# A change to a kernel

A Trainium2 kernel in Tile for eight cores. Each change is traced through the code before it is run; then its result is given, and at the end why.

## The inputs

From the reference program:

~~~python
kernel_name = 'mk_hybrid_d1_jaxref_r8_93badb'
~~~

The reference program's inputs, by name, type and shape, before any split over the cores:

~~~text
L0_attn_a_x: bfloat16 [4, 1024, 128]
L0_attn_a_Wqkv: bfloat16 [384, 128]
L0_attn_a_bqkv: bfloat16 [384]
L0_attn_a_Wo: bfloat16 [128, 128]
L0_attn_a_bo: bfloat16 [128]
L0_attn_b_W_in: bfloat16 [2, 512, 128]
L0_attn_b_conv_w: bfloat16 [2, 256, 4]
L0_attn_b_conv_b: bfloat16 [2, 256]
L0_attn_b_W_x: bfloat16 [2, 40, 256]
L0_attn_b_W_dt: bfloat16 [2, 256, 8]
L0_attn_b_b_dt: bfloat16 [2, 256]
L0_attn_b_A_log: bfloat16 [2, 256, 16]
L0_attn_b_D: bfloat16 [2, 256]
L0_attn_b_W_out: bfloat16 [2, 128, 256]
L0_ffn_gate_weight: bfloat16 [8, 128]
L0_ffn_shared_gate_up: bfloat16 [1876, 128]
L0_ffn_shared_down: bfloat16 [128, 938]
L0_ffn_experts_gate_up: bfloat16 [8, 1876, 128]
L0_ffn_experts_down: bfloat16 [8, 128, 938]
~~~

## The kernel

This version passes the check below. Parts that the changes do not touch are left out, as marked.

~~~python
import contextlib
import numpy as np
import ml_dtypes
import concourse.bass as bass
import concourse.tile as tile
from concourse import mybir
from concourse.libnrt import (
    PhysicalAddress,
    get_dma_mask_from_physical,
    logical_to_physical_core_id,
)
BF = mybir.dt.bfloat16
F32 = mybir.dt.float32
I32 = mybir.dt.int32
AF = mybir.ActivationFunctionType
ALU = mybir.AluOpType
AX = mybir.AxisListType
ET = mybir.EngineType
GROUPS = [list(range(8))]
ALL3 = ("core_a", "core_b", "hbm")
D = 128
I = 938
LAG = 3
CAP = 112
EPS = 1e-5
def input_shard_spec():
    return {
        "L0_attn_a_x": (("core_a", "core_b"), None, None),
        "L0_attn_b_W_dt": (None, "hbm", None),
        "L0_attn_b_b_dt": (None, "hbm"),
        "L0_attn_b_A_log": (None, "hbm", None),
        "L0_attn_b_D": (None, "hbm"),
        "L0_ffn_experts_gate_up": (ALL3, None, None),
        "L0_ffn_experts_down": (ALL3, None, None),
    }
def bc(ap, axis, n):
    a = ap.unsqueeze(axis)
    shape = list(a.shape)
    shape[axis] = n
    return a.to_broadcast(shape)
CB = {}
CF = {}
def _tables():
    b, f = [], []
    def add(dst, lst, name, arr):
        arr = np.asarray(arr, np.float32).reshape(128, -1)
        o = sum(a.shape[1] for a in lst)
        dst[name] = (o, o + arr.shape[1])
        lst.append(arr)
    p = np.arange(128)
    add(CB, b, "ident", np.eye(128))
    add(CB, b, "tri", (p[:, None] < p[None, :]))
    add(CB, b, "ones", np.ones((128, 128)))
    e = np.zeros((128, 248))
    e[p, 120 + p % 8] = 1.0
    add(CB, b, "esel", e)
    add(CB, b, "iota", np.tile(np.arange(CAP) - 256.0, (128, 1)))
    add(CB, b, "grp", (p[:, None] // 8 == np.arange(16)[None, :]))
    add(CB, b, "mod", (p[:, None] % 8 == np.arange(8)[None, :]))
    m = np.full((128, 64), -1e30)
    for r in range(128):
        m[r, r % 32 + 1 : r % 32 + 33] = 0.0
    m0 = m.copy()
    m0[:, :32] = -1e30
    add(CB, b, "mask", m)
    add(CF, f, "identf", np.eye(128))
    add(CF, f, "hm", (p[:, None] // 8 == np.arange(16)[None, :]))
    add(CF, f, "slot", p[:, None] - 256.0)
    tb = np.concatenate(b, 1).astype(ml_dtypes.bfloat16)
    tf = np.concatenate(f, 1).astype(np.float32)
    mk = np.stack([m0, m], 1).astype(ml_dtypes.bfloat16)
    return tb, tf, mk
def kernel(tc, ins, outs):
# ... lines 74 to 82 left out
    with es:
        P1 = es.enter_context(tc.sbuf_pool(name="persist", bufs=1))
        WK = es.enter_context(tc.sbuf_pool(name="work", bufs=2))
        PS = es.enter_context(tc.psum_pool(name="psum", bufs=2))
        def sb(shape, dt, name):
            return P1.tile(shape, dt, name=name)
        def bank(tag, shape, dt=F32, bufs=None):
            n = {"s": 2, "w": 2, "t": 1, "o": 1, "m": 2}[tag]
            return PS.tile(shape, dt, name="ps_" + tag, tag=tag, bufs=n)
# ... lines 92 to 94 left out
        def big():
            return WK.tile([128, 4096], BF, name="big", tag="big", bufs=4)
# ... lines 97 to 102 left out
        def load_ffn(eng, wn, dn, gu, dw):
            eng.dma_start(
                out=wn[0:42, 7:16:8, :], in_=gu.rearrange("(k r) d -> r k d", k=2)[896:I]
            )
            for k in range(2):
                eng.dma_start(
                    out=wn[:, 8 * k : 8 * k + 7, :],
                    in_=gu[I * k : I * k + 896, :].rearrange("(p c) d -> p c d", p=128),
                )
            eng.dma_start(out=dn[:, 0:I], in_=dw)
# ... lines 113 to 115 left out
        def load_x(k):
            nc.sync.dma_start(
                out=xb[k][:], in_=x_in[0, bass.ds(hb * 256 + 512 * k, 256), :].rearrange("(q p) d -> p q d", p=128)
            )
            nc.sync.dma_start(out=xh[k][:, 0, :], in_=x_in[0, bass.ds(hb * 224 if k == 0 else hb * 256 + 480, 32), :])
        xr = [sb([128, 2, D], BF, f"xr{k}") for k in range(2)]
        def load_xr(k):
            nc.sync.dma_start(
                out=xr[k][:], in_=x_in[0, bass.ds(hb * 256 + 512 * k, 256), :].rearrange("(p q) d -> p q d", q=2)
            )
# ... lines 126 to 145 left out
        W = ins["L0_attn_b_W_in"]
# ... lines 147 to 171 left out
        def cb(name):
            return cbt[:, CB[name][0] : CB[name][1]]
        def cf(name):
            return cft[:, CF[name][0] : CF[name][1]]
        ident, tri, ones, esel, iota = cb("ident"), cb("tri"), cb("ones"), cb("esel"), cb("iota")
        identf, hm, slot = cf("identf"), cf("hm"), cf("slot")
        mine = big()[:, 0:3072]
# ... lines 179 to 191 left out
        def transpose_ffn(wn, dn, dst, engs):
            for part in range(3):
                ps = bank("m", [128, 8, 128], BF)
                for c in range(8):
                    src = wn[:, 8 * part + c, :] if part < 2 else dn[:, c:896:7] if c < 7 else dn[:, 896:1024]
                    nc.tensor.transpose(ps[:, c, :], src, ident)
                o = dst[:, 1024 * part : 1024 * part + 1024]
                s = ps[:].rearrange("p c d -> p (c d)")
                if engs[part] == "v":
                    nc.vector.tensor_copy(o, s)
                else:
                    nc.scalar.copy(o, s)
# ... lines 204 to 235 left out
        def gate_weights():
            gateT_ = sb([128, 8], F32, "gateT")
            ps = bank("m", [128, 8, 128], BF)
            nc.tensor.transpose(ps[:, 0, 0:8], gate_n[:], ident[0:8, 0:8])
            nc.vector.tensor_copy(gateT_[:], ps[:, 0, 0:8])
            return gateT_
        def mamba_weights():
# ... lines 243 to 252 left out
            def layer(l):
# ... lines 254 to 270 left out
                for h in range(2):
                    for b in range(2):
                        nc.vector.tensor_copy(wbc[:, h, b], bc(ps[:, 3 + h, 8 + 16 * b : 24 + 16 * b], 2, 8))
                wdtT = sb([8, 128], BF, f"wdtT{l}")
                nc.vector.tensor_copy(wdtT[:], ps[0:8, 5, :])
# ... lines 276 to 289 left out
        def layernorm(x, P, n, o, split=False):
            st = WK.tile([128, 2, 6], F32, name="ln_st", bufs=3)
            mv = WK.tile([128, 2, 2], F32, name="ln_mv", bufs=3)
            rs = WK.tile([128, 2], F32, name="ln_rs", bufs=3)
            for i in range(n):
                nc.vector.bn_stats(st[:P, i, :], x[:P, i, :])
                nc.vector.bn_aggr(mv[:P, i, :], st[:P, i, :])
            marks["ln"] = nc.vector.tensor_scalar_add(rs[:P, 0:n], mv[:P, 0:n, 1], EPS).ins
            pw = nc.gpsimd.tensor_tensor(rs[:P, 0:n], rs[:P, 0:n], nhalf[:P, 0:n], ALU.pow)
            def normalize():
                for i in range(n):
                    nc.vector.tensor_scalar(o[:P, i, :], x[:P, i, :], mv[:P, i, 0:1], rs[:P, i : i + 1], ALU.subtract, ALU.mult)
            if split:
                return normalize
            normalize()
            return pw
        x1 = [sb([128, 2, D], F32, f"x1_{k}") for k in range(2)]
        xn_all = []
        for k in range(2):
            xn = WK.tile([128, 2, D], BF, name="a_xn")
            xnh = WK.tile([128, 1, D], BF, name="a_xnh")
            pw = layernorm(xb[k], 128, 2, xn)
            if k == 0:
                pw0 = layernorm(xh[k], 32, 1, xnh)
                with tc.issue_after(pw0.ins):
                    inc = cc.remote_dma_broadcast_einops(wall[:], mine, remote_sem=cc.sems[0], repeat="R p f -> S p R f")
                cc.wait_inc(cc.sems[0], inc, acquire=[wall[:]])
            else:
                pw = layernorm(xh[k], 32, 1, xnh)
            xn_all.append((xn, xnh))
        sel = sb([128, 16, 128], BF, "sel")
        vws = [
            WK.tile([128, 4, 512], BF, name="b_hs", bufs=3)[:].rearrange("p a t -> p (a t)")[:, 0:1152].rearrange(
                "p (s g a d) -> p s g a d", s=8, g=8, a=2
            )
            for _ in range(2)
        ]
        with tc.issue_after(pw.ins):
            for vw in vws:
                nc.gpsimd.memset(vw, 0.0)
                nc.gpsimd.memset(vw[0:64, :, :, 0, 8:9], 1.0)
                nc.gpsimd.memset(vw[64:128, :, :, 1, 8:9], 1.0)
            for g in range(16):
                nc.gpsimd.tensor_copy(sel[:, g, :].rearrange("p (n j) -> p n j", n=16), bc(ident[:, 8 * g : 8 * g + 8], 1, 16))
        def scale_taps(l):
            o = WK.tile([128, 4, 512], BF, name="b_hs", bufs=3)[:, 0:2, :].rearrange("p h (k d) -> p h k d", k=4)
            for h in range(2):
                nc.gpsimd.tensor_tensor(o[:, h], bc(win[:, l, h, :], 1, 4), bc(cwb[:, l, h, :], 2, 128), ALU.mult)
            return o.rearrange("p h k d -> p (h k) d")
        scaled0 = scale_taps(0)
        al = sb([128, 2, 16, 8], BF, "al")
        for l in range(2):
            nc.gpsimd.tensor_tensor(al[:, l], bc(alog[:, l, :], 2, 8), bc(cb("mod"), 1, 16), ALU.mult)
        anchors = []
        def attention(k):
            xn, xnh = xn_all[k]
            xnT = WK.tile([128, 288], BF, name="a_xnT")
            tp = bank("w", [128, 8, 128], BF)
            for q in range(2):
                nc.tensor.transpose(tp[:, q, :], xn[:, q, :], ident)
            nc.tensor.transpose(tp[:, 2, 0:32], xnh[0:32, 0, :], ident[0:32, 0:32])
            nc.vector.tensor_copy(xnT[:, 32:288], tp[:, 0:2, :].rearrange("p q d -> p (q d)"))
            nc.vector.tensor_copy(xnT[:, 0:32], tp[:, 2, 0:32])
            qps = bank("m", [128, 512])
            nc.tensor.matmul(qps[:, 0:256], lhsT=wqkvT[:, 0, :], rhs=xnT[:, 32:288], start=True, stop=True)
            qT = WK.tile([128, 256], BF, name="a_qT")
            nc.scalar.activation(qT[:], qps[:, 0:256], AF.Identity, bias=bqs[:], scale=8.0 ** -0.5)
            kps = bank("m", [128, 512])
            nc.tensor.matmul(kps[:, 0:288], lhsT=wqkvT[:, 1, :], rhs=xnT[:], start=True, stop=True)
            kT = WK.tile([128, 288], BF, name="a_kT")
            nc.scalar.activation(kT[:], kps[:, 0:288], AF.Identity, bias=bqkv[:, 1:2])
            yield
            qm = big()[:].rearrange("p (c s h i) -> p c s h i", c=4, s=8, h=4)
            for h in range(16):
                qp, h4, a = h // 8, (h // 2) % 4, h % 2
                qd = qm[:, 2 * qp + a, :, h4, :]
                qs = qT[:].rearrange("p (s i) -> p s i", s=8)
                if h4 == 3 or (h4 == 2 and qp):
                    nc.scalar.activation(qd, qs, AF.Copy, scale=hm[:, h : h + 1])
                else:
                    nc.vector.tensor_scalar_mul(qd, qs, hm[:, h : h + 1])
            for s4 in range(2):
                vps = bank("m", [128, 4, 128])
                for s in range(4):
                    s0 = 32 * (4 * s4 + s)
                    for a in range(2):
                        nc.tensor.matmul(
                            vps[64 * a : 64 * a + 64, s, :], lhsT=xnT[:, s0 : s0 + 64], rhs=wqkvT[:, 2, :], start=True, stop=True
                        )
                v5 = vps[:].rearrange("p s (g a d) -> p s g a d", g=8, a=2)
                o = vws[k][:, 4 * s4 : 4 * s4 + 4]
                cp = nc.vector.tensor_copy if s4 else nc.scalar.copy
                for a in range(2):
                    cp(o[64 * a : 64 * a + 64, :, :, a, 0:8], v5[64 * a : 64 * a + 64, :, :, a, :])
            yield
            for t in range(2):
                yps = bank("o", [128, 8, 2, 9])
                for b in range(2):
                    sp = 2 * t + b
                    S = bank("s", [128, 2, 4, 64])
                    if k == 0 and sp == 0:
                        nc.tensor.matmul(S[:, 0], lhsT=ident, rhs=bc(mask2[:, 0, :], 1, 4), start=True, stop=False, skip_group_check=True)
                        nc.tensor.matmul(
                            S[:, 1], lhsT=ident, rhs=bc(cb("mask"), 1, 4), start=False, stop=False, skip_group_check=True
                        )
                    else:
                        nc.tensor.matmul(
                            S[:].rearrange("p s q k -> p (s q) k"), lhsT=ident, rhs=bc(cb("mask"), 1, 8), start=True, stop=False, skip_group_check=True
                        )
                    for s in range(2):
                        sg = 2 * sp + s
                        for qd in range(4):
                            nc.tensor.matmul(
                                S[:, s, qd, :],
                                lhsT=qm[:, qd, sg, :, :].rearrange("p h i -> p (h i)"),
                                rhs=kT[:, 32 * sg : 32 * sg + 64],
                                start=False,
                                stop=(s == 1 and qd == 3),
                                skip_group_check=True,
                            )
                    nmx = WK.tile([128, 8], BF, name="a_mx", bufs=3)
                    Sv = S[:].rearrange("p s q k -> p (s q) k")
                    nc.vector.tensor_reduce(nmx[:], Sv, AX.X, ALU.max, negate=True)
                    nc.tensor.matmul(Sv, lhsT=ident, rhs=bc(nmx[:], 2, 64), start=False, stop=True, skip_group_check=True)
                    pb = WK.tile([128, 512], BF, name="c1")[:].rearrange("p (a b) -> p a b", a=4)
                    nc.scalar.activation(pb.rearrange("p a b -> p (a b)"), S[:].rearrange("p s q k -> p (s q k)"), AF.Exp)
                    tp = bank("w", [128, 8, 128], BF)
                    for j in range(4):
                        nc.tensor.transpose(tp[:, j, :], pb[:, j, :], ident)
                    pT = WK.tile([128, 512], BF, name="c2")[:].rearrange("p (a b) -> p a b", a=4)
                    ex = nc.scalar.copy(pT, tp[:, 0:4, :])
                    for s in range(2):
                        sg = 2 * sp + s
                        pr = 32 * (sg % 4)
                        for qp in range(2):
                            for h4 in range(4):
                                nc.tensor.matmul(
                                    yps[pr : pr + 32, 4 * qp + h4, :, :],
                                    lhsT=pT[:, 2 * s + qp, 32 * h4 : 32 * h4 + 32],
                                    rhs=vws[k][:, sg, 4 * qp + h4, :, :],
                                    start=True,
                                    stop=True,
                                )
                    yield
                rc = WK.tile([128, 16], F32, name="a_rc")
                y9 = yps[:].rearrange("p g a e -> p (g a) e")
                nc.vector.reciprocal(rc[:], y9[:, :, 8])
                yn = WK.tile([128, 16, 8], BF, name="a_yn")
                nc.vector.tensor_tensor(yn[:], y9[:, :, 0:8], bc(rc[:], 2, 8), ALU.mult)
                tp = bank("w", [128, 8, 128], BF)
                nc.tensor.transpose(tp[:, 0, :], yn[:].rearrange("p h d -> p (h d)"), ident)
                yT = WK.tile([128, 128], BF, name="a_yT")
                nc.vector.tensor_scalar_add(yT[:], tp[:, 0, :], bqkv[:, 2:3])
                ops = bank("m", [128, 2, 128])
                rows = slice(64 * t, 64 * t + 64)
                yq = yT[:].rearrange("c (p q) -> c q p", q=2)
                for q in range(2):
                    nc.tensor.matmul(ops[rows, q, :], lhsT=yq[:, q, :], rhs=wqkvT[:, 3, :], start=True, stop=False)
                    mm = nc.tensor.matmul(ops[rows, q, :], lhsT=ones[0:1, 0:64], rhs=bo_row[:], start=False, stop=True)
                last = nc.vector.tensor_add(x1[k][rows, :, :], ops[rows, :, :], xr[k][rows, :, :])
                anchors[0:] = [last.ins, mm.ins, ex.ins]
                yield
        less = sb([128, 1], F32, "less")
        nc.gpsimd.memset(less[:], -1.0)
        idle = sb([128, 1], BF, "idle")
        def moe(xin, xout, both, k, table=True, lag=2, deep=False, late=False):
            xn = WK.tile([128, 2, D], F32, name="m_xn", bufs=1)
            normalize = layernorm(xin, 128, 2, xn, split=True)
            yield
            normalize()
            yield
            tpf = bank("t", [128, 2, 128])
            for q in range(2):
                nc.tensor.transpose(tpf[:, q, :], xn[:, q, :], identf)
            yield
            xTf = WK.tile([128, 256], F32, name="m_xTf", bufs=1)
            nc.vector.tensor_copy(xTf[:], tpf[:].rearrange("p q d -> p (q d)"))
            xT = both["xT"][:, k, :]
            nc.scalar.copy(xT, tpf[:].rearrange("p q d -> p (q d)"))
            xnb = WK.tile([128, 2, D], BF, name="m_xnb", bufs=1)
            nc.scalar.copy(xnb[:], xn[:])
            yield
            lg = bank("t", [128, 2, 8])
            for q in range(2):
                nc.tensor.matmul(lg[:, q, :], lhsT=xTf[:, 128 * q : 128 * q + 128], rhs=gateT[:], start=True, stop=True)
            yield
            t8 = WK.tile([128, 2, 8], F32, name="m_t8")
            for q in range(2):
                nc.vector.max(t8[:, q, :], lg[:, q, :])
            mk = WK.tile([128, 2, 8], BF, name="m_mk")
            nc.vector.tensor_tensor(mk[:], lg[:], bc(t8[:, :, 1], 2, 8), ALU.is_ge)
            ex = WK.tile([128, 2, 8], F32, name="m_ex")
            nc.vector.tensor_tensor(ex[:], lg[:], bc(t8[:, :, 0], 2, 8), ALU.subtract)
            if table:
                nc.scalar.activation(ex[:], ex[:], AF.Exp)
                nc.scalar.activation(idle[:], ex[:, 0, 0:1], AF.Silu)
            else:
                v = WK.tile([128, 2, 8], F32, name="m_v")
                nc.scalar.activation(v[:], ex[:], AF.Silu, bias=less[:])
                nc.vector.scalar_tensor_tensor(ex[:], ex[:], -1.0, v[:], ALU.add, ALU.subtract)
                nc.vector.reciprocal(ex[:], ex[:])
                nc.vector.tensor_mul(ex[:], ex[:], v[:])
            yield
            pos = bank("t", [128, 3, 8])
            nc.tensor.matmul(pos[:, 0, :], lhsT=tri, rhs=mk[:, 0, :], start=True, stop=True)
            nc.tensor.matmul(pos[:, 1, :], lhsT=ones, rhs=mk[:, 0, :], start=True, stop=False)
            nc.tensor.matmul(pos[:, 1, :], lhsT=tri, rhs=mk[:, 1, :], start=False, stop=True)
            nc.tensor.matmul(pos[0:1, 2, :], lhsT=ones[:, 0:1], rhs=mk[:, 0, :], start=True, stop=False)
            nc.tensor.matmul(pos[0:1, 2, :], lhsT=ones[:, 0:1], rhs=mk[:, 1, :], start=False, stop=True)
            yield
            pm = both["pm"][:, 2 * k : 2 * k + 2, :]
            nc.vector.scalar_tensor_tensor(pm, pos[:, 0:2, :], -256.0, mk[:], ALU.add, ALU.mult)
            nc.vector.tensor_reduce(both["count"][:, k : k + 1], pos[0:1, 2, :], AX.X, ALU.max)
            cw = both["cw"][:, 2 * k : 2 * k + 2, :]
            def weights():
                zs = WK.tile([128, 2], F32, name="m_zs")
                nc.vector.tensor_reduce(zs[:], ex[:], AX.X, ALU.add)
                exm = WK.tile([128, 2, 8], F32, name="m_exm")
                nc.vector.tensor_mul(exm[:], ex[:], mk[:])
                den = WK.tile([128, 2], F32, name="m_den")
                nc.vector.tensor_reduce(den[:], exm[:], AX.X, ALU.add)
                nc.vector.scalar_tensor_tensor(den[:], zs[:], 1e-8, den[:], ALU.mult, ALU.add)
                nc.vector.reciprocal(den[:], den[:])
                nc.vector.tensor_tensor(cw, exm[:], bc(den[:], 2, 8), ALU.mult)
            if not late:
                weights()
            yield
            pT = bank("t", [8, 256])
            for q in range(2):
                nc.tensor.transpose(pT[:, 128 * q : 128 * q + 128], pm[:, q, :], identf)
            yield
            pTs = WK.tile([8, 256], BF, name="m_pT")
            nc.scalar.copy(pTs[:], pT[:])
            pd = tc.dram_tile([8, 256], BF, name="dram_pos")
            nc.sync.dma_start(out=pd, in_=pTs[:])
            pbc = WK.tile([128, 8, 256], BF, name="m_pbc", bufs=2)
            nc.sync.dma_start(out=pbc[0:CAP], in_=bc(pd, 0, CAP))
            G = WK.tile([128, 2, 8, CAP], BF, name="m_G", bufs=1)
            for e in range(8):
                for q in range(2):
                    nc.vector.tensor_scalar(G[:, q, e, :], iota, pm[:, q, e : e + 1], None, ALU.is_equal)
            if late:
                weights()
            yield
            xg = WK.tile([128, 8, CAP], BF, name="m_xg", bufs=2)
            for e4 in range(2):
                gp = bank("t", [128, 4, CAP])
                for j in range(4):
                    for q in range(2):
                        nc.tensor.matmul(
                            gp[:, j, :], lhsT=xnb[:, q, :], rhs=G[:, q, 4 * e4 + j, :], start=(q == 0), stop=(q == 1)
                        )
                nc.scalar.copy(xg[:, 4 * e4 : 4 * e4 + 4, :], gp[:])
                yield
            cp = bank("t", [128, 8])
            cs = WK.tile([128, 8], F32, name="m_cs")
            S = pbc
            def extras(i):
                if i == 3:
                    for e in range(8):
                        for q in range(2):
                            nc.tensor.matmul(
                                cp[0:CAP, e : e + 1], lhsT=G[:, q, e, :], rhs=cw[:, q, e : e + 1], start=(q == 0), stop=(q == 1)
                            )
                if i == 5:
                    nc.vector.tensor_copy(cs[0:CAP], cp[0:CAP])
                if i == 11:
                    nc.vector.tensor_scalar(S[0:CAP], pbc[0:CAP], slot[0:CAP], None, ALU.is_equal)
            ys = WK.tile([128, 8, 128], BF, name="m_ys", bufs=2)
            yps = {}
            def down(e, c4, h):
                Wt = wall[:, e, :]
                if e % 4 == 0 and c4 == 0:
                    yps[0] = bank("o", [128, 4, 128])
                yp = yps[0]
                for j in range(4):
                    c = 4 * c4 + j
                    nc.tensor.matmul(
                        yp[0:CAP, e % 4, :],
                        lhsT=h[:, j, :],
                        rhs=Wt[:, 2048 + 128 * c : 2176 + 128 * c],
                        start=(e % 4 == 0 and c == 0),
                        stop=(e % 4 == 3 and c == 7),
                        skip_group_check=True,
                    )
                if e % 4 == 3 and c4 == 1:
                    nc.vector.tensor_tensor(
                        ys[0:CAP, e - 3 : e + 1, :], yp[0:CAP], bc(cs[0:CAP, e - 3 : e + 1], 2, 128), ALU.mult
                    )
            queue = []
            def later(f, *a):
                queue.append((f, a))
                if len(queue) > lag:
                    f, a = queue.pop(0)
                    f(*a)
            for e in range(8):
                Wt = wall[:, e, :]
                for c4 in range(2):
                    third = deep and (2 * e + c4) % 3 == 2
                    g = bank("m" if third else "s", [128, 4, CAP])
                    u = bank("m" if third else "w", [128, 4, CAP])
                    for j in range(4):
                        c = 4 * c4 + j
                        nc.tensor.matmul(g[:, j, :], lhsT=Wt[:, 128 * c : 128 * c + 128], rhs=xg[:, e, :], start=True, stop=True)
                    for j in range(4):
                        c = 4 * c4 + j
                        nc.tensor.matmul(
                            u[:, j, :], lhsT=Wt[:, 1024 + 128 * c : 1152 + 128 * c], rhs=xg[:, e, :], start=True, stop=True
                        )
                    sg = WK.tile([128, 4, CAP], BF, name="m_sg", bufs=2)
                    nc.scalar.activation(sg[:], g[:], AF.Silu)
                    h = WK.tile([128, 4, CAP], BF, name="m_h", bufs=2)
                    nc.vector.tensor_mul(h[:], u[:], sg[:])
                    later(down, e, c4, h)
                    extras(2 * e + c4)
                    yield
            def down_shared(c2, h):
                if c2 == 0:
                    yps[1] = bank("o", [128, 2, 128])
                op = yps[1]
                for j in range(2):
                    c = 2 * c2 + j
                    for q in range(2):
                        nc.tensor.matmul(
                            op[:, q, :],
                            lhsT=h[:, j, 128 * q : 128 * q + 128],
                            rhs=wsh[:, 2048 + 128 * c : 2176 + 128 * c],
                            start=(c == 0 and q == 0),
                            stop=False,
                            skip_group_check=True,
                        )
            for c2 in range(4):
                g = bank("s", [128, 2, 256])
                u = bank("w", [128, 2, 256])
                for j in range(2):
                    c = 2 * c2 + j
                    nc.tensor.matmul(g[:, j, :], lhsT=wsh[:, 128 * c : 128 * c + 128], rhs=xT, start=True, stop=True)
                for j in range(2):
                    c = 2 * c2 + j
                    nc.tensor.matmul(u[:, j, :], lhsT=wsh[:, 1024 + 128 * c : 1152 + 128 * c], rhs=xT, start=True, stop=True)
                sg = WK.tile([128, 512], BF, name="c1")[:].rearrange("p (a b) -> p a b", a=2)
                nc.scalar.activation(sg, g[:], AF.Silu)
                h = WK.tile([128, 512], BF, name="c2")[:].rearrange("p (a b) -> p a b", a=2)
                nc.vector.tensor_mul(h, u[:], sg)
                later(down_shared, c2, h)
                yield
            while queue:
                f, a = queue.pop(0)
                f(*a)
            op = yps[1]
            for e in range(8):
                for q in range(2):
                    nc.tensor.matmul(
                        op[:, q, :],
                        lhsT=S[0:CAP, e, 128 * q : 128 * q + 128],
                        rhs=ys[0:CAP, e, :],
                        start=False,
                        stop=(e == 7 and q == 1),
                        skip_group_check=True,
                    )
            nc.vector.tensor_add(xout, op[:], xin[:])
            yield
        def together():
            return dict(
                xT=WK.tile([128, 2, 256], BF, name="m_xT", bufs=1),
                pm=WK.tile([128, 4, 8], F32, name="m_pm", bufs=1),
                cw=WK.tile([128, 4, 8], BF, name="m_cw", bufs=1),
                count=WK.tile([1, 2], F32, name="m_cnt", bufs=1),
            )
        def overflow_flag(both):
            over = WK.tile([1, 2], I32, name="m_over")
            c = both["count"]
            nc.vector.tensor_max(c[:, 0:1], c[:, 0:1], c[:, 1:2])
            nc.vector.tensor_scalar(over[:], c[:, 0:1].to_broadcast([1, 2]), float(CAP), None, ALU.is_gt)
            both["over"] = over
        def overflow_share(both):
            ov = both["ov"] = WK.tile([128, 4, 8], BF, name="m_ov", bufs=1)
            nc.vector.scalar_tensor_tensor(ov[:], both["pm"][:], CAP - 256.0, both["cw"][:], ALU.is_ge, ALU.mult)
        def overflow(both, xs):
            n = nc.values_load(both["over"][0:1, 0:1], engines=[ET.PE, ET.Activation, ET.Pool], min_val=0, max_val=1)
            acc = WK.tile([128, 512], F32, name="b_u", bufs=1)
            xT = both["xT"][:].rearrange("p k t -> p (k t)")
            for half in range(2):
                with tc.If(n > 0):
                    for e in range(4 * half, 4 * half + 4):
                        Wt = wall[:, e, :]
                        dg = WK.tile([128, 4, 128], BF, name="b_dt", bufs=2)
                        nc.gpsimd.tensor_tensor(dg[:], bc(ident, 1, 4), bc(both["ov"][:, :, e], 2, 128), ALU.mult)
                        op = bank("m", [128, 512])
                        nc.tensor.matmul(op[:], lhsT=ones, rhs=dg[:].rearrange("p a b -> p (a b)"), start=True, stop=True)
                        share = WK.tile([128, 512], BF, name="b_dtu", bufs=2)
                        nc.scalar.copy(share[:], op[:])
                        yp = bank("m", [128, 512])
                        for c in range(8):
                            g, u = bank("s", [128, 512]), bank("w", [128, 512])
                            nc.tensor.matmul(g[:], lhsT=Wt[:, 128 * c : 128 * c + 128], rhs=xT, start=True, stop=True)
                            nc.tensor.matmul(u[:], lhsT=Wt[:, 1024 + 128 * c : 1152 + 128 * c], rhs=xT, start=True, stop=True)
                            sg = WK.tile([128, 512], BF, name="b_ch", bufs=4)
                            nc.scalar.activation(sg[:], g[:], AF.Silu)
                            h = WK.tile([128, 512], BF, name="b_ch", bufs=4)
                            nc.scalar.copy(h[:], u[:])
                            nc.gpsimd.tensor_mul(h[:], h[:], sg[:])
                            nc.tensor.matmul(
                                yp[:], lhsT=Wt[:, 2048 + 128 * c : 2176 + 128 * c], rhs=h[:], start=(c == 0), stop=(c == 7)
                            )
                        if e == 0:
                            nc.scalar.copy(acc[:], yp[:])
                            nc.gpsimd.tensor_mul(acc[:], acc[:], share[:])
                        else:
                            y = WK.tile([128, 512], F32, name="b_BC")
                            nc.scalar.copy(y[:], yp[:])
                            nc.gpsimd.tensor_mul(y[:], y[:], share[:])
                            nc.gpsimd.tensor_add(acc[:], acc[:], y[:])
                    if half == 1:
                        tp = bank("m", [128, 4, 128])
                        for q in range(4):
                            nc.tensor.transpose(tp[:, q, :], acc[:, 128 * q : 128 * q + 128], identf)
                        y = WK.tile([128, 512], F32, name="b_BC")
                        nc.scalar.copy(y[:], tp[:].rearrange("p q d -> p (q d)"))
                        yv = y[:].rearrange("p (k q d) -> p k q d", k=2, q=2)
                        for k in range(2):
                            nc.gpsimd.tensor_add(xs[k][:], xs[k][:], yv[:, k])
                yield
        x2 = [sb([128, 2, D], F32, f"x2_{k}") for k in range(2)]
        lnx = [sb([128, 2, D], F32, f"lnx{k}") for k in range(2)]
        x3 = x1
        SEM = {("h", 0): 1, ("h", 1): 2, ("y", 0): 3, ("y", 1): 4, ("o", 0): 5, ("o", 1): 6, ("f", 0): 7, ("f", 1): 8}
        def norm_send(k):
            normalize = layernorm(x2[k], 128, 2, lnx[k], split=True)
            yield
            normalize()
            yield
            tpf = bank("t", [128, 2, 128])
            for q in range(2):
                nc.tensor.transpose(tpf[:, q, :], lnx[k][:, q, :], identf)
            yield
            hs = WK.tile([128, 256], BF, name="n_hs")
            nc.scalar.copy(hs[:].rearrange("c (p q) -> c q p", q=2), tpf[:])
            o = 3 + 512 * k
            def plan(r):
                dst = hp0[:, o + 256 * (r % 2) : o + 256 * (r % 2) + 256]
                return [(r - r % 2 + j, hs[:], dst) for j in range(2)]
            nc.gpsimd.tensor_add(lnx[k][:], lnx[k][:], x2[k][:])
            send(SEM["h", k], 16, 8, plan)
            cc.wait_inc(cc.sems[SEM["h", k]], 16, expected_ns=2000, acquire=[hp0[:, o : o + 512]])
            yield
        hsl = {}
        live = {}
        def prep(l, k, tags="mmmmmm"):
            w = mw[l]
            vec = w["vec"]
            hp = hp0 if l == 0 else hp1
            t0 = 512 * k
            tag = iter(tags)
            u = WK.tile([128, 2, 512], BF, name="b_u", bufs=1)
            z = WK.tile([128, 512], BF, name="b_z")
            for h in range(2):
                ups = bank(next(tag), [128, 512])
                for j in range(4):
                    nc.tensor.matmul(
                        ups[:], lhsT=w["winT"][:, 4 * h + j, :], rhs=hp[:, t0 + j : t0 + j + 512], start=(j == 0), stop=(j == 3)
                    )
                nc.scalar.activation(u[:, h, :], ups[:], AF.Silu, bias=vec[:, h : h + 1])
            yield
# ... lines 754 to 759 left out
            dt = WK.tile([128, 512], BF, name="b_dt", bufs=2)
            nc.scalar.activation(dt[:], dps[:], AF.Softplus, bias=vec[:, 2:3])
            dtu = WK.tile([128, 512], BF, name="b_dtu", bufs=2)
            BC = WK.tile([128, 2, 512], BF, name="b_BC")
# ... lines 764 to 777 left out
        def spread(l, k):
            v = live[l, k]
            for g in range(16):
                if g % 4 == 0:
                    x_ = v["x", g // 4] = big()[:].rearrange("p (w g t) -> p w g t", w=2, g=4)
                    nc.sync.dma_start(
                        out=x_[:, 1].rearrange("p g t -> p (g t)"),
                        in_=bc(v["dr"][:, g : g + 4, :].rearrange("j g t -> j (g t)"), 0, 16),
                    )
                dps = bank("s", [128, 512])
# ... lines 788 to 790 left out
        def times_b(l, k, i):
            v = live[l, k]
            x_ = v["x", i][:, 1]
            nc.vector.tensor_tensor(x_, x_, bc(v["BC"][:, 0, :], 1, 4), ALU.mult)
        def scan(l, k):
            v = live[l, k]
            BC = v["BC"]
            yps = v["y"] = bank("m", [128, 512])
            nc.tensor.matmul(yps[:], lhsT=mw[l]["dd"][:], rhs=v["u"][:, 0, :], start=True, stop=False)
            late = []
            def collect(g, ch):
                nc.tensor.matmul(yps[:], lhsT=esel[:, 120 - 8 * g : 248 - 8 * g], rhs=ch[:], start=False, stop=(g == 15))
            times_b(l, k, 0)
            for g in range(16):
                if g % 4 == 0:
                    hs = WK.tile([128, 4, 512], BF, name="b_hs", bufs=3)
                x_ = v["x", g // 4]
                a, b, h = x_[:, 0, g % 4, :], x_[:, 1, g % 4, :], hs[:, g % 4, :]
                if g % 4 == 2 and g < 12:
                    times_b(l, k, g // 4 + 1)
                init = 0.0 if k == 0 else carry[l][:, g : g + 1]
                nc.vector.tensor_tensor_scan(h, a, b, init, ALU.mult, ALU.add)
                if k == 0 and g % 4 == 3:
                    nc.gpsimd.tensor_copy(carry[l][:, g - 3 : g + 1], hs[:, :, 511])
                ch = WK.tile([128, 512], BF, name="b_ch", bufs=4)
                (nc.vector if g > 13 and (l, k) == (1, 1) else nc.gpsimd).tensor_mul(ch[:], h, BC[:, 1, :])
                late.append((g, ch))
                if g >= LAG:
                    collect(*late.pop(0))
                yield
            while len(late) > 1:
                collect(*late.pop(0))
            yield
            collect(*late.pop(0))
        def finish(l, k):
            v = live[l, k]
            y = WK.tile([128, 512], BF, name="b_yt", bufs=2)
            nc.vector.tensor_mul(y[:], v["y"][:], v["z"][:])
            if l == 0:
                def plan(r):
                    return [(r - r % 2 + j, y[:], yg[k][:, r % 2, :]) for j in range(2)]
                send(SEM["y", k], 16, 8, plan)
                cc.wait_inc(cc.sems[SEM["y", k]], 16, expected_ns=2000, acquire=[yg[k][:]])
            else:
                def plan(r):
                    return [(r - r % 2 + j, y[:, 256 * j : 256 * j + 256], yo[k][:, r % 2, :]) for j in range(2)]
                send(SEM["o", k], 16, 8, plan)
                cc.wait_inc(cc.sems[SEM["o", k]], 16, expected_ns=2000, acquire=[yo[k][:]])
        def post(l, k, tag="m"):
            if l == 0:
                ps = bank(tag, [128, 512])
                for r in range(2):
                    nc.tensor.matmul(ps[:], lhsT=mw[0]["woutT"][:, r, :], rhs=yg[k][:, r, :], start=(r == 0), stop=(r == 1))
                yield
                nc.scalar.copy(hp1[:, 3 + 512 * k : 515 + 512 * k], ps[:])
            else:
                ps = bank(tag, [128, 2, 128])
                yq = yo[k][:].rearrange("c r (p q) -> c r q p", q=2)
                for q in range(2):
                    for r in range(2):
                        nc.tensor.matmul(
                            ps[:, q, :], lhsT=yq[:, r, q, :], rhs=mw[1]["woutT"][:, r, :],
                            start=(r == 0), stop=(r == 1),
                        )
                yield
                nc.vector.tensor_add(x3[k][:], ps[:], lnx[k][:])
        def output(k):
            plan = lambda r: [(0, fin[k][:].rearrange("p q d -> p (q d)"), every[k][:, r, :])]
            send(SEM["f", k], 32, 4, plan)
            for arm in tc.SwitchCoreId([ET.Pool], n=128):
                if arm.logical % 8 == 0:
                    cc.wait_inc(cc.sems[SEM["f", k]], 32, acquire=[every[k][:]])
            ov = out[:, 512 * k : 512 * k + 512, :].rearrange("b (h p q) d -> p b h (q d)", h=2, q=2)
            ev = every[k][:].rearrange("p (b h) c -> p b h c", h=2)
            for b in range(4):
                (nc.sync if b % 2 or k == 0 else nc.scalar).dma_start(out=ov[:, b], in_=ev[:, b])
        fin = [sb([128, 2, D], BF, f"fin{k}") for k in range(2)]
        def step(gen, n):
            for _ in range(n):
                if next(gen, gen) is gen:
                    return False
            return True
        def run(*gens):
            gens = list(gens)
            while gens:
                gens = [g for g in gens if step(g, 1)]
        a0, a1 = attention(0), attention(1)
        step(a0, 3)
        gateT = gate_weights()
        step(a1, 2)
        run(a0)
        both = together()
        m0 = moe(x1[0], x2[0][:], both, 0, lag=0)
        m1 = moe(x1[1], x2[1][:], both, 1, table=False)
        step(m0, 2)
        with contextlib.ExitStack() as after:
            for ins_ in anchors:
                after.enter_context(tc.issue_after(ins_))
            layer = mamba_weights()
        run(a1)
        step(m0, 10)
        step(m1, 8)
        overflow_flag(both)
        overflow_share(both)
        ovf = overflow(both, x1)
        step(m0, 6)
        step(m1, 2)
        step(m0, 4)
        step(ovf, 1)
        step(m1, 2)
        with contextlib.ExitStack() as after:
            for ins_ in anchors:
                after.enter_context(tc.issue_after(ins_))
            mw = [layer(0)]
        step(m0, 2)
        transpose_ffn(wn_s, dn_s, wsh, "svs")
        mw.append(layer(1))
        step(m0, 6)
        step(ovf, 1)
        run(m0)
        es.enter_context(tc.manual_schedule(engines={ET.Activation, ET.PE, ET.DVE}))
        def weave(*plan):
            for i in range(0, len(plan), 2):
                step(plan[i], plan[i + 1])
        n0 = norm_send(0)
        p = prep(0, 0, "mmmmtt")
        weave(n0, 1, m1, 1, n0, 1, m1, 2, n0, 1, m1, 1, n0, 1, m1, 4, p, 1, m1, 1, p, 2, m1, 11)
        n1 = norm_send(1)
        sp = spread(0, 0)
        sc = scan(0, 0)
        weave(sp, 2, sc, 1, m1, 1, n1, 1, sp, 2, sc, 1, n1, 1, n1, 1, sp, 2, n1, 1, sp, 2)
        p = prep(0, 1, "wtwotw")
        weave(sp, 4, sc, 2, p, 1, sc, 2, p, 1, sc, 4, p, 1, sp, 2, sc, 1, sp, 2)
        sp = spread(0, 1)
        for _ in range(7):
            weave(sp, 1, sc, 1)
        weave(sp, 1)
        run(sc)
        sc = scan(0, 1)
        step(sc, 2)
        finish(0, 0)
        def chain(sp, sc, l, k, nl, nk):
            p = prep(nl, nk, "wwtowt")
            o = post(0, nk, "o")
            weave(sp, 3, sc, 1, sp, 3, o, 1, sc, 1, sp, 2, o, 1, p, 1, sc, 2, p, 1, sc, 5, p, 1)
            sp = spread(nl, nk)
            for _ in range(5):
                weave(sc, 1, sp, 1)
            step(sp, 3)
            run(sc)
            sc = scan(nl, nk)
            step(sc, 2)
            finish(l, k)
            return sp, sc
        sp, sc = chain(sp, sc, 0, 1, 1, 0)
        sp, sc = chain(sp, sc, 1, 0, 1, 1)
        o = post(1, 0)
        weave(sp, 4, sc, 1, sp, 4, sc, 1, o, 1, sc, 1, o, 1)
        both = together()
        m0 = moe(x3[0], fin[0][:], both, 0)
        for _ in range(10):
            weave(m0, 1, sc, 1)
        weave(sc, 1, m0, 4)
        run(sc)
        finish(1, 1)
        step(m0, 6)
        m1 = moe(x3[1], fin[1][:], both, 1, table=False, deep=True, late=True)
        o = post(1, 1, "t")
        weave(o, 1, m0, 1, o, 1, m1, 1, m0, 1, m1, 1, m0, 1, m1, 1, m0, 1, m1, 2, m0, 1, m1, 1, m0, 1, m1, 1, m0, 1)
        ovf = overflow(both, (fin[0], x3[1]))
        weave(m1, 1)
        overflow_flag(both)
        weave(m1, 1, m0, 1, m1, 1)
        overflow_share(both)
        weave(m0, 1, ovf, 1, m1, 1, m0, 1, m0, 1, m1, 1)
        run(m0)
        step(m1, 4)
        step(ovf, 1)
        output(0)
        run(m1)
        output(1)
~~~

## The check

Each version is built for the chip and then run in the instruction-level simulator with its race detector on. The run must end, and the outputs must be finite and agree with the reference within bounds. A version can fail by a data race, a semaphore race, a deadlock, NaN or inf, wrong values, a read of memory that it has not written, or a refusal by the build. The simulator fills memory that was never written with NaN and refuses most reads of bytes that still belong to an earlier tile. Tile gives a tile its slot at its first write; tiles of one tag take their slots in the order in which the code first writes them, while other ready work may be reordered; a deadlock over slots is found when the kernel is built. The race detector takes semaphore waits and drains, with what follows from them, as order. Queue order serves between TensorE's matmuls and transposes, except in the row-tile case below; on another engine it does not order a compute instruction's write after an earlier compute instruction's read, whatever the distance. It also counts as data races, when nothing orders them, two engines on one PSUM bank and 32-partition quadrant, reads included; two matmuls from different row tiles of one tiling mode into one bank and quadrant; and two Pool instructions in which different Q7 cores both read or both write the same 16 partitions, the cores being counted from each operand's start partition. A wait on an engine's compute instruction covers its earlier compute instructions. Most reads of SBUF or PSUM bytes last written under another tensor's name are refused, padding included.

## Change 1, to the kernel above

~~~diff
--- before.py
+++ after.py
@@ -452,7 +452,7 @@
         less = sb([128, 1], F32, "less")
         nc.gpsimd.memset(less[:], -1.0)
         idle = sb([128, 1], BF, "idle")
-        def moe(xin, xout, both, k, table=True, lag=2, deep=False, late=False):
+        def moe(xin, xout, both, k, table=True, lag=2, deep=False, late=False, sums="ooo"):
             xn = WK.tile([128, 2, D], F32, name="m_xn", bufs=1)
             normalize = layernorm(xin, 128, 2, xn, split=True)
             yield
@@ -525,9 +525,10 @@
             pbc = WK.tile([128, 8, 256], BF, name="m_pbc", bufs=2)
             nc.sync.dma_start(out=pbc[0:CAP], in_=bc(pd, 0, CAP))
             G = WK.tile([128, 2, 8, CAP], BF, name="m_G", bufs=1)
-            for e in range(8):
-                for q in range(2):
-                    nc.vector.tensor_scalar(G[:, q, e, :], iota, pm[:, q, e : e + 1], None, ALU.is_equal)
+            places = bc(bc(iota, 1, 4), 1, 2)
+            for e4 in range(2):
+                es_ = slice(4 * e4, 4 * e4 + 4)
+                nc.vector.tensor_tensor(G[:, :, es_, :], places, bc(pm[:, :, es_], 3, CAP), ALU.is_equal)
             if late:
                 weights()
             yield
@@ -560,7 +561,7 @@
             def down(e, c4, h):
                 Wt = wall[:, e, :]
                 if e % 4 == 0 and c4 == 0:
-                    yps[0] = bank("o", [128, 4, 128])
+                    yps[0] = bank(sums[e // 4], [128, 4, 128])
                 yp = yps[0]
                 for j in range(4):
                     c = 4 * c4 + j
@@ -605,7 +606,7 @@
                     yield
             def down_shared(c2, h):
                 if c2 == 0:
-                    yps[1] = bank("o", [128, 2, 128])
+                    yps[1] = bank(sums[2], [128, 2, 128])
                 op = yps[1]
                 for j in range(2):
                     c = 2 * c2 + j
@@ -947,14 +948,14 @@
         o = post(1, 0)
         weave(sp, 4, sc, 1, sp, 4, sc, 1, o, 1, sc, 1, o, 1)
         both = together()
-        m0 = moe(x3[0], fin[0][:], both, 0)
+        m0 = moe(x3[0], fin[0][:], both, 0, sums="omo")
         for _ in range(10):
             weave(m0, 1, sc, 1)
         weave(sc, 1, m0, 4)
         run(sc)
         finish(1, 1)
         step(m0, 6)
-        m1 = moe(x3[1], fin[1][:], both, 1, table=False, deep=True, late=True)
+        m1 = moe(x3[1], fin[1][:], both, 1, table=False, late=True, sums="omo")
         o = post(1, 1, "t")
         weave(o, 1, m0, 1, o, 1, m1, 1, m0, 1, m1, 1, m0, 1, m1, 1, m0, 1, m1, 2, m0, 1, m1, 1, m0, 1, m1, 1, m0, 1)
         ovf = overflow(both, (fin[0], x3[1]))
@@ -962,7 +963,7 @@
         overflow_flag(both)
         weave(m1, 1, m0, 1, m1, 1)
         overflow_share(both)
-        weave(m0, 1, ovf, 1, m1, 1, m0, 1, m0, 1, m1, 1)
+        weave(m0, 1, m1, 1, m0, 1, ovf, 1, m0, 1, m1, 1)
         run(m0)
         step(m1, 4)
         step(ovf, 1)
~~~

### Trace

1. Hunks in order.
 - `moe` gains `sums="ooo"`.
 - The sixteen `tensor_scalar` writes of `G` become two `tensor_tensor` writes, from `places` (iota broadcast) and `pm` broadcast over CAP.
 - `down` takes its bank from `sums[e // 4]`, and `down_shared` from `sums[2]`.
 - Second-layer `m0` gets `sums="omo"`. `m1` loses `deep=True` and also gets "omo".
 - In the last weave, the first `ovf` step moves from after the first `m0` step to after the second, and `m1`'s step comes before it.
 - Tags touched: "o" (1 slot), "m" (2 slots), and "s"/"w" (2 each) through the loss of `deep`.

2. Shapes of the new `G` write. `iota` is `cbt[:, ...]`, [128,112]. `bc(iota, 1, 4)` gives [128,4,112], and the outer `bc(..., 1, 2)` gives [128,2,4,112] with free steps 0, 0, 1. `pm[:, :, es_]` is [128,2,4]; `bc(..., 3, CAP)` gives [128,2,4,112] with steps 8, 1, 0. The output `G[:, :, es_, :]` is [128,2,4,112] with steps 896, 112, 1. Trips: e4=0 covers experts 0..3 and e4=1 covers 4..7, so every element that step 11 and `extras(3)` read is written under the name `m_G`. All three shapes agree.

3. Is the operand form legal on VectorE? Each pattern has three free dimensions beside the partition. The Trainium skill's scalar-operand page gives the tensor-tensor layout as three 3-D patterns, and its SBUF page carries the partition count separately as active channels, so three free dimensions fit. Both inputs lie in SBUF and start at partition 0, so the different-quadrant hang condition is not met. The comparison form of `tensor_tensor` appears already as `nc.vector.tensor_tensor(mk[:], lg[:], ..., ALU.is_ge)`, and mixed input dtypes appear in `tensor_mul(h[:], u[:], sg[:])`. Legal on the printed evidence.

4. Do the values stay the same? `iota` holds -256..-145 in bf16, integers of magnitude at most 256, hence exact. `pm` is fp32, (pos-256)*mk: for a chosen token with pos=5 it is -251, equal to iota[5] only; for an unchosen token it is 0, equal to none. VectorE computes in fp32, so the compare yields the same 0/1 values as the old pointer scalar. With pos >= 112 no column matches, as before. `pm` is written in step 8 of the generator and `G` in step 10, both on VectorE through tracked tiles. Values unchanged.

5. Numbering the generator steps of `moe`:
 - 1 to 10 run up to `G`; 11 and 12 are `xg`.
 - 13..28 are iterations i=0..15; 29..32 are shared c2=0..3; 33 is the combine.
 With lag 2, `down` number i is issued in iteration i+2. The first sum bank is written from step 15 (i=0) and read by `ys` in step 22 (i=7). The second runs from step 23 (i=8) to step 30 (i=15, issued at c2=1). The shared bank runs from step 31 to step 33. With "omo" the life of the m bank is therefore steps 23..30.

6. Could `m0`'s step 23 find no "m" slot under the manual order? Holders before it: scan(1,1) holds one, read by `nc.vector.tensor_mul(y[:], v["y"][:], v["z"][:])` in `finish(1,1)`, which precedes `step(m0, 6)`. That call carries `m0` from 14 to 20. post(1,0) took the other and its `tensor_add` ran before `m0` began. `post(1, 1, "t")` uses "t". So both m slots are released by earlier program positions when step 23 writes.

7. Now the weave with `m0`, `m1` and `ovf`. After step 20 the long weave takes `m0` 21, 22, 23, 24, 25, 26, 27 and `m1` 1..7. Then come `m1` 8, the flag, `m1` 9, `m0` 28, `m1` 10, and the share. The new line gives `m0` 29, `m1` 11, `m0` 30, `ovf`, `m0` 31, `m1` 12. Would `ovf` run short, since it holds two m banks at once (`op` and `yp`)? At `m0` 29 the m sum is still open, and the old position would have held it across the If with only one slot left. At the new position step 30 has issued `down(7, 1, h)` and its `tensor_tensor` into `ys`, the last reader. That reader is on VectorE and depends on PE work before the If, and `ovf` issues nothing on VectorE, so its release does not wait on the If. The moved step closes the suspicion.

8. Second `ovf` step: `run(m0)` ends `m0`, `step(m1, 4)` carries `m1` from 12 to 16, then `ovf`. `m1` holds "o" from step 15 (its first sum) but opens "m" only at 23. `ovf` uses m for `op`, `yp` and `tp`, plus s and w. `m1`'s g and u are each read inside their own step. The old `deep` would have put g/u on "m"; at step 15 (2e+c4=2) those too were consumed in-step. No open m tile remains here.

9. Tag "o", one slot: `m0` sum 1 is released at 22, `m0` shared spans 31..33, `m1` sum 1 spans 15..22 after `run(m0)`, and `m1` shared begins at 31. No overlap. In `m1` the m sum spans 23..30 with no other m user after `ovf`. First-layer calls keep "ooo", including lag=0, so nothing there moves.

10. Accumulation: `start=(e % 4 == 0 and c == 0)` fires at e=0 and at e=4, each on its own tile. The PSUM page says this clears the whole 2 KiB bank over the quadrants written; 112 columns round to all four. The tile [128,4,128] fp32 is exactly 2048 bytes, so no other group shares the bank, and later experts overwrite and then accumulate. `yps[0]` is rebound at i=8, after i=7 has read the old one. Only rows 0:CAP are read back, all of them written.

11. Data feeding the moved `ovf`: `both["over"]` and `both["ov"]` are written before it, with `cw` from `m1` step 10, where `late` weights follow `G`. `fin[0]` is added to only in half 1, after `run(m0)` writes it. `m1` step 11 moving ahead uses "t" and `m_xg` (two slots); "t" is free of `cp` since `m0` step 18, and `ovf` uses neither. The removed `tensor_scalar` writes carried no explicit waits.

12. Weighing: no fault was found. The riskiest new access is the second sum in "m" beside `ovf`'s two m banks; the line `weave(m0, 1, m1, 1, m0, 1, ovf, 1, m0, 1, m1, 1)` closes it by placing `ovf` after step 30. A small doubt stays over the doubled broadcast in `places`. The forecast is that the version passes.

Verdict before the run: it passes the check (chance of passing: 88 in 100).

### Result

The version passed the check.

## Why change 1 passed

A near version deadlocked:

~~~text
concourse.bass_interp.DeadlockException: Deadlock detected!
Tile ps_m_4608 (needed by I-4605, BassTileConditionalBlock from kernel.py::674) is waiting for a slot of tag 'm' of pool 'psum' (bufs=2); only 1 of that tag's slots is held (by ps_m_4425), but this control-flow block can't start until as many are free as its body uses.
If the tiles on a line above must be live at the same time, raise bufs= for their tag or give some of them another tag.
Core 0, ins I-4970, InstMatmult from kernel.py::540 deadlocked waiting for instruction I-4605, BassTileConditionalBlock from kernel.py::674 to start in instruction I-4970
[cut]
~~~

From that version to this one:

~~~diff
--- before.py
+++ after.py
@@ -956,5 +956,5 @@
         finish(1, 1)
         step(m0, 6)
-        m1 = moe(x3[1], fin[1][:], both, 1, table=False, late=True, sums="mom")
+        m1 = moe(x3[1], fin[1][:], both, 1, table=False, late=True, sums="omo")
         o = post(1, 1, "t")
         weave(o, 1, m0, 1, o, 1, m1, 1, m0, 1, m1, 1, m0, 1, m1, 1, m0, 1, m1, 2, m0, 1, m1, 1, m0, 1, m1, 1, m0, 1)
@@ -964,5 +964,5 @@
         weave(m1, 1, m0, 1, m1, 1)
         overflow_share(both)
-        weave(m0, 1, ovf, 1, m1, 1, m0, 1, m0, 1, m1, 1)
+        weave(m0, 1, m1, 1, m0, 1, ovf, 1, m0, 1, m1, 1)
         run(m0)
         step(m1, 4)
~~~

The place most easily broken is the first `ovf` step. Its `tc.If` body takes `op` and `yp` from tag "m", and that tag has two slots. With `sums="omo"`, `m0` opens its second sum in "m" at its step 23. The last reader, the `tensor_tensor` into `ys`, is issued at step 30.

The passing line `weave(m0, 1, m1, 1, m0, 1, ovf, 1, m0, 1, m1, 1)` runs steps 29 and 30 before the If, so the reader that frees the sum does not follow the block.

The near version put `ovf` after step 29. Its message says the block `can't start until as many are free as its body uses`, with one slot held by `ps_m_4425`, by the printed order `m0`'s second sum, the only "m" tile still open there. The blocked InstMatmult I-4970 is likely `m1`'s first `xg` matmul, the next step in that weave. The reader at step 30 stood behind it, so the slot could not be freed. The deciding rule comes from the message.

The other differing line matters for the second If. With "mom", `m1` would open its first sum in "m" at step 15 and still hold it at step 16, where `ovf` resumes. That would likely block as well (not run). "omo" puts this sum in "o".

On a chip. No chip run of this version is shown, and a pass in the simulator leaves that open.

The trace in hindsight. The forecast was right. Step 7 decided it: it placed the end of `m0`'s "m" sum at step 30 and the moved If after it, and named the old position as the one that leaves a single slot. The near run confirms that account. Step 8 covers the second If, where `m1` at step 16 holds "o" and not "m".



The counts in steps 5, 7 and 9 come out the same on recounting. The pass settles step 12's doubt over the doubled broadcast in `places` for the build and the simulator only. Steps 2 to 4 take `iota` from `cbt`, whose tile is made in left-out lines.

To carry over. When a PSUM sum moves to another tag, count that tag's open tiles at each conditional block whose body uses it. If the body needs all the slots, every earlier holder that the body does not itself use must have its last use issued before the block wherever the manual order would otherwise keep that use, or the work that feeds it, behind the block.
